# A change to a kernel

A Trainium2 kernel in raw Bass. Each change is traced through the code before it is run; then its result is given, and at the end why.

## The inputs

From the reference program:

~~~python
kernel_name = 'mk_adaln_ffn_d1_seqx_r4_611d1b'
_drawn_inputs = setup_inputs
def setup_inputs(seed: int=0):
    np.random.seed(seed)
    _w = jnp.asarray
    def _rec_inputs():
        import jax
        import jax.numpy as jnp
        _rk = jax.random.key(seed)
        x = -7.109e-05 + 0.9999 * jax.random.normal(jax.random.fold_in(_rk, 1), (64, 64, 1024), jnp.float32)
        _lenS = 64 - jax.random.randint(jax.random.fold_in(_rk, 7), (64,), 0, max(1, 64 // 4) + 1, jnp.int32)
        _lenS2 = 64 - jax.random.randint(jax.random.fold_in(_rk, 8), (64,), 0, max(1, 64 // 4) + 1, jnp.int32)
        itok_B_0_15 = jax.random.randint(jax.random.fold_in(_rk, 11), (64,), 0, 16, jnp.int32)
        return (x, itok_B_0_15)
    x, itok_B_0_15 = _rec_inputs()
    def _L0_cond_setup():
        import jax, jax.numpy as jnp
        import numpy as np
        NUM_CONDITIONS = 16
        IN_CH = 64
        OUT_CH = 64
        B = 64
        T = 1024
        key = jax.random.key(seed)
        k_x, k_w, k_c = jax.random.split(key, 3)
        x = jax.random.normal(k_x, (B, IN_CH, T), dtype=jnp.float32)
        bound = float(np.sqrt(6.0 / IN_CH))
        weights = jax.random.uniform(k_w, (NUM_CONDITIONS, IN_CH, OUT_CH), dtype=jnp.float32, minval=-bound, maxval=bound)
        condition = jax.random.randint(k_c, (B,), 0, NUM_CONDITIONS, dtype=jnp.int64)
        return {'x': x, 'weights': weights, 'condition': condition}
    _L0_cond_all = _L0_cond_setup()
    _L0_cond_in = {k: v for k, v in _L0_cond_all.items() if k in ('weights',)}
    del _L0_cond_all
    def _L0_ffn_setup():
        import jax, jax.numpy as jnp
        import numpy as np
        TOP_K = 2
        key = jax.random.key(seed)
        k0, k1, k2 = jax.random.split(key, 3)
        B, S, D, H, E = (4, 512, 1024, 1024, 8)
        sc = 1.0 / np.sqrt(D).astype(np.float32)
        x = jax.random.normal(k0, (B, S, D), dtype=jnp.float32)
        W_gate = jax.random.normal(k1, (D, E), dtype=jnp.float32) * sc
        b_gate = jnp.zeros((E,), dtype=jnp.float32)
        W_e = jax.random.normal(k2, (E, D, H), dtype=jnp.float32) * sc
        b_e = jnp.zeros((E, H), dtype=jnp.float32)
        return {'x': x, 'W_gate': W_gate, 'b_gate': b_gate, 'W_e': W_e, 'b_e': b_e}
    _L0_ffn_all = _L0_ffn_setup()
    _L0_ffn_in = {k: v for k, v in _L0_ffn_all.items() if k in ('W_gate', 'b_gate', 'W_e', 'b_e')}
    del _L0_ffn_all
    return {'x': x, 'itok_B_0_15': itok_B_0_15, 'L0_cond_weights': _L0_cond_in['weights'], 'L0_ffn_W_gate': _L0_ffn_in['W_gate'], 'L0_ffn_b_gate': _L0_ffn_in['b_gate'], 'L0_ffn_W_e': _L0_ffn_in['W_e'], 'L0_ffn_b_e': _L0_ffn_in['b_e']}
def setup_inputs(seed=0):
    import zlib
    import numpy as np
    out = dict(_drawn_inputs(seed))
    spreads = {'L0_ffn_b_gate': (0.0, 0.1), 'L0_ffn_b_e': (0.0, 0.1)}
    factors = {}
    for name, (base, spread) in spreads.items():
        noise = np.random.default_rng([zlib.crc32(name.encode()), seed]).standard_normal(out[name].shape)
        drawn = base * np.exp(spread * noise) if base else spread * noise
        out[name] = jnp.asarray(drawn.astype(out[name].dtype))
    for name, factor in factors.items():
        out[name] = (out[name] * factor).astype(out[name].dtype)
    return out
~~~

## The kernel

This version passes the check below. Parts that the changes do not touch are left out, as marked.

~~~python
from contextlib import ExitStack
import numpy as np
import concourse.bass as bass
from concourse import mybir
from concourse.alu_op_type import AluOpType as ALU
P = 128
F32, F32R, BF16 = mybir.dt.float32, mybir.dt.float32r, mybir.dt.bfloat16
I32, U32 = mybir.dt.int32, mybir.dt.uint32
ACTF = mybir.ActivationFunctionType
AX = mybir.AxisListType
BANK = 512
class Chain:
    def __init__(self, eng, sem):
        self.eng, self.sem, self.n = eng, sem, 0
    def __call__(self, ins):
        self.n += 1
        ins.then_inc(self.sem, 1)
        self.eng.wait_ge(self.sem, self.n)
def build(nc, x, itok, cond_w, gate_w, gate_b, exp_w, exp_b, out, y_dram, table):
    B, C, D = x.shape
    NCOND = cond_w.shape[0]
    E, _, H = exp_w.shape
    TOK = B * C
    PAIR = P // C
    KD = D // P
    NH = H // BANK
    NTILE = TOK // P
# ... lines 28 to 38 stand in the diff
    DQ = D // Q
    WARM = 40
    LAND = 16 * 2 * G
    RAW = 4
    HALF = RAW * H
    SURE = 2 * TOK // P
# ... lines 45 to 48 left out
    slots_by = table.rearrange("(i c a) o -> i c (a o)", i=R, a=Q)
    w_rows = exp_w.rearrange("e (k p) h -> (e k p) h", p=P)
    with ExitStack() as ctx:
        def sb(name, shape, dt=F32):
            return ctx.enter_context(nc.sbuf_tensor(name, shape, dt))
        def pb(name, shape, dt=F32):
            return ctx.enter_context(nc.psum_tensor(name, shape, dt))
        def sem(name):
            return ctx.enter_context(nc.semaphore(name))
        w_hi = sb("w_hi", [P, 4 * HALF], F32R)
        w_lo = sb("w_lo", [P, 4 * HALF], F32R)
        ys = sb("ys", [P, G, D])
        raw = sb("raw", [P, RAW, H])
        rows = sb("rows", [P, G, D])
        a_hi = sb("a_hi", [P, 2, D], F32R)
        a_lo = sb("a_lo", [P, 2, D], F32R)
        bias = sb("bias", [P, 2 * H])
# ... lines 66 to 69 left out
        first = sb("first", [P, EARLY], U32)
        first_to = sb("first_to", [P, EARLY], U32)
        behind = sb("behind", [P, EARLY])
        part_q = sb("part_q", [P, 1])
        part_n = sb("part_n", [P, 1])
        ident = sb("ident", [P, P])
        tile_e = sb("tile_e", [1, NL], I32)
# ... lines 77 to 104 stand in the diff
        cw = raw[:, 3, :].rearrange("p (n c) -> p n c", n=NCOND)
        bd = raw[:, 2, 0:G * P].rearrange("p (g c) -> p g c", g=G)
        ones_f = raw[:, 2, G * P:G * P + P]
        before = raw[:, 2, G * P + P:G * P + P + P // 2].bitcast(BF16)
        ones = raw[:, 2, G * P + P + P // 2:G * P + 2 * P].bitcast(BF16)
# ... lines 110 to 115 stand in the diff
            at = used[0]
            used[0] += n
            return words[0:parts, at:at + n]
        L = word(G * E).rearrange("p (g e) -> p g e", g=G)
        L2 = word(G * E).rearrange("p (g e) -> p g e", g=G)
        eq = word(G * E).rearrange("p (g e) -> p g e", g=G)
        oh = word(2 * G * E).rearrange("p (r g e) -> p r g e", r=2, g=G)
# ... lines 123 to 129 stand in the diff
        LT = words[0:2 * E, used[0]:used[0] + G * P]
        ge = ge_at.rearrange("p (t e) -> p t e", t=NL)
        assert used[0] - B + max(NL * (E - 1), B + G * P) <= COLS * Q
        lines = idx_row[:, :].bitcast(F32)
        sums = lines[0:1, 0:2 * NL].rearrange("p (r t) -> p r t", r=2)
        it_f = lines[0:1, 2 * NL:3 * NL]
        it_i = lines[0:1, 0:NL].bitcast(I32)
        halves = ge_at[:, 0:NL]
        assert 3 * NL <= COLS
        psO = [pb(f"psO{i}", [P, D]) for i in range(2)]
        psT = pb("psT", [P, KD, P])
# ... lines 141 to 144 left out
        def gate_side(w, g, s=None):
            at = w[:, (g % 2) * (G * D) + 2 * HALF:(g % 2 + 1) * (G * D) + 2 * HALF]
            at = at.rearrange("p (k c) -> p k c", k=KD)
            return at if s is None else at[:, :, s * P:(s + 1) * P]
        s_xin = [sem(f"s_xin{i}") for i in range(G)]
        s_xout = [sem(f"s_xout{i}") for i in range(G)]
        s_yout = [sem(f"s_yout{i}") for i in range(G)]
        s_raw0 = [sem(f"s_raw0{i}") for i in range(RAW)]
# ... lines 153 to 160 stand in the diff
        s_bd0, s_bd, s_y, s_yc = sem("s_bd0"), sem("s_bd"), sem("s_y"), sem("s_yc")
        s_t, s_thi, s_tc = sem("s_t"), sem("s_thi"), sem("s_tc")
        s_gw2, s_g, s_LT, s_u = sem("s_gw2"), sem("s_g"), sem("s_LT"), sem("s_u")
        s_mask, s_rank, s_rr, s_adr, s_sched = sem("s_mask"), sem("s_rank"), sem("s_rr"), sem("s_adr"), sem("s_sched")
        s_hi, s_split, s_bias = sem("s_hi"), sem("s_split"), sem("s_bias")
        s_un, s_to = sem("s_un"), sem("s_to")
        s_zt, s_ahi, s_alo, s_mm = sem("s_zt"), sem("s_ahi"), sem("s_alo"), sem("s_mm")
        s_bo, s_out, s_add = sem("s_bo"), sem("s_out"), sem("s_add")
        s_tab, s_idx, s_ixg, s_ixs, s_sp, s_step = (
            sem("s_tab"), sem("s_idx"), sem("s_ixg"), sem("s_ixs"), sem("s_sp"), sem("s_step"))
        STORES = range(1, NG - 1)
        left = [(0, 0), (0, 2)] + [(g, 0) for g in STORES] + [(NG - 1, 0), (NG - 1, 2)]
        assert 2 * len(left) + STORED * len(STORES) == NTILE
        SPLITS = {2: 0, 3: 2, 5: 4, 6: 6}
        def tile(i, c):
# ... lines 176 to 182 stand in the diff
                with eng.If(n > t):
                    do()
            return there
# ... lines 186 to 192 stand in the diff
                def load(n):
                    sp.dma_start(rows[:, n % G, :], x_rows[n * P:(n + 1) * P, :]).then_inc(s_xin[n % G], 16)
                def store(g, s):
                    sp.wait_ge(s_xin[s], g * 16 + 16)
                    n = g * G + s
                    sp.dma_start(out[n * P:(n + 1) * P, :], rows[:, s, :]).then_inc(s_xout[s], 16)
                def turn(g):
                    for s in range(G):
                        if g in STORES and s < STORED:
                            store(g, G - STORED + s)
                        sp.wait_ge(s_y, g * G + s + 1)
                        if g in STORES and s >= G - STORED:
                            sp.wait_ge(s_xout[s], (g - STORES[0] + 1) * 16)
# ... lines 206 to 212 left out
                def copy(c):
                    g, s = left[c]
                    if c >= 2:
                        sp.wait_ge(s_copy[c % 2], c // 2 * 16)
                    at = slice((g * G + s) * P, (g * G + s + 2) * P)
                    sp.dma_start(out[at, :], x_rows[at, :]).then_inc(s_copy[c % 2], 16)
                sp.dma_start(cond, itok).then_inc(s_cw, 16)
                for i in range(PAIR):
                    sp.dma_start(cw[C * i:C * (i + 1), :, :], cond_w.rearrange("n c d -> c n d")).then_inc(s_cw, 16)
                for s in range(G):
                    load(s)
                    if s == 0:
                        sp.dma_start(gb[:, :], gate_b.partition_broadcast(P)).then_inc(s_gb, 16)
                for g in range(NG - 1):
                    turn(g)
# ... lines 228 to 243 stand in the diff
                        sp.wait_ge(s_split, KD + k - RAW + 1)
                    load_chunk(1, k)
                with sp.Fori(2, E, 1) as e:
                    for k in range(KD):
                        sp.wait_ge(s_split, e * KD + (k - RAW + 1))
                        sp.sem_inc(s_sp, 1)
                        load_chunk(e, k)
                    sp.wait_ge(s_split, e * KD + 1)
                    sp.sem_inc(s_sp, 1)
                    load_bias(e)
                sp.wait_ge(s_bias, 16 * E)
            @block.gpsimd
            def _(pool):
# ... lines 257 to 274 left out
                def load_first(k):
# ... lines 276 to 279 left out
                    if k >= RAW:
                        pool.wait_ge(s_split, k - RAW + 1)
                    pool.dma_start(chunk[k % RAW], w_rows[k * P:(k + 1) * P, :]).then_inc(s_raw0[k % RAW], 16)
                def route(g):
                    pool.wait_ge(s_adr, g + 1)
                    for r in range(2):
                        for s in range(G):
                            n = g * G + s
                            pool.indirect_dma_start(
                                out=table, out_offset=bass.IndirectOffsetOnAxis(ap=adr[:, g, r, s:s + 1], axis=0),
                                in_=toks[:, n:n + 1], in_offset=None).then_inc(s_sc[g], 16)
                def early(t):
                    pool.wait_ge(s_first[max(0, t - 2)], 16 * Q)
                    upto = max(t + 2, NG - 4)
                    if t == 0:
                        pool.wait_ge(s_spare, 32)
# ... lines 296 to 307 stand in the diff
                    c = pool.value_load(tile_c[0:1, bass.ds(n, 1)], min_val=0, max_val=COLS - 1)
                    nc.gpsimd.tensor_copy(idx_g[:, slot:slot + 1, :], idx_all[:, bass.ds(c, 1), :]).then_inc(s_ixg, 1)
                    pool.wait_ge(s_ixg, n - (EARLY - 1))
                    pool.sem_inc(s_step, 1)
                    for a in range(Q):
                        pool.indirect_dma_start(
                            out=rows[:, slot, a * DQ:(a + 1) * DQ], out_offset=None, in_=y_parts,
                            in_offset=bass.IndirectOffsetOnAxis(ap=idx_g[:, slot, a:a + 1], axis=0)
                            ).then_inc(s_yg[slot], 16)
                def regather(t):
                    pool.wait_ge(s_zt, t[0] - (EARLY + 1))
                    gather(t)
                def scatter_early(t):
# ... lines 321 to 327 stand in the diff
                def scatter(t):
                    n, half, m = t
                    pool.wait_ge(s_add, n * 16)
                    c = pool.value_load(tile_c[0:1, bass.ds(n, 1)], min_val=0, max_val=COLS - 1)
                    nc.gpsimd.tensor_copy(idx_s[:, m:m + 1], idx_row[:, bass.ds(c, 1)]).then_inc(s_ixs, 1)
                    pool.wait_ge(s_ixs, n - (EARLY - 1))
                    pool.wait_ge(s_out, n + 1)
                    pool.sem_inc(s_step, 1)
                    pool.indirect_dma_start(
                        out=out, out_offset=bass.IndirectOffsetOnAxis(ap=idx_s[:, m:m + 1], axis=0),
                        in_=o_sb[m], in_offset=None, compute_op=ALU.add).then_inc(s_add, 16)
                for k in range(RAW):
                    load_first(k)
                route(0)
                route(1)
                for k in range(RAW, KD):
# ... lines 344 to 385 stand in the diff
                pool.wait_ge(s_add, pool.value_load(tiles_n[0:1, 0:1], min_val=SURE, max_val=NT) * 16)
            @block.tensor
            def _(pe):
                def product(n):
# ... lines 390 to 394 left out
                    for h in range(D // BANK):
                        last = nc.tensor.matmul(psO[s % 2][:, h * BANK:(h + 1) * BANK], bd[:, s, :],
                                                rows[:, s, h * BANK:(h + 1) * BANK], start=True, stop=True)
                    last.then_inc(s_y, 1)
                def transposes(n):
                    at = place(n)
                    if n < NTILE:
                        pe.wait_ge(s_yc, n + 1)
                    else:
                        pe.wait_ge(s_un, n - NTILE + 1)
                    for k in range(KD):
# ... lines 406 to 413 stand in the diff
                    if part == 0:
                        if g:
                            pe.wait_ge(s_LT, g)
                        pe.wait_ge(s_tc, (place(g * G + G - 1) + 1) * 2)
                    for k in range(part * (KD // 2), (part + 1) * (KD // 2)):
                        nc.tensor.matmul(psG[0:2 * E, :], wg2[:, k, :], gate_side(w_hi, g)[:, k, :],
                                         start=(k == 0), stop=False, skip_group_check=True)
                        last = nc.tensor.matmul(psG[0:E, :], wg2[:, k, 0:E], gate_side(w_lo, g)[:, k, :],
                                                start=False, stop=(k == KD - 1), skip_group_check=True)
                    if part == 1:
                        last.then_inc(s_g, 1)
                def unstack(g):
# ... lines 426 to 428 left out
                    for s in range(G):
                        at = sums_at.start + s * E
                        last = nc.tensor.matmul(psR[:, at:at + E], LT[:, s * P:(s + 1) * P], stack[:, :],
                                                start=True, stop=True)
                    last.then_inc(s_u, 1)
                def ranks(g):
# ... lines 435 to 437 left out
                    last = nc.tensor.matmul(psR[:, ranks_at], ones, seen[:, 0:G, :].rearrange("p g e -> p (g e)"),
                                            start=False, stop=True)
                    if g in FLOOR or g == NG - 1:
                        last = nc.tensor.matmul(psR[:, total_at], ones, seen[:, G, :], start=True, stop=True)
                    last.then_inc(s_rank, 1)
                def products(t, e, slot, hooks={}):
                    n, half, m = t
                    p = m % 2
                    for k in range(KD):
# ... lines 447 to 450 left out
                        for a, ws in ((a_hi, (w_hi, w_lo)), (a_lo, (w_hi,))):
                            for w in ws:
                                for h in range(NH):
                                    last = nc.tensor.matmul(
# ... lines 455 to 459 left out
                def early_products(t, hooks={}):
# ... lines 461 to 465 left out
                    pe.wait_ge(s_split, RAW)
                    products(tile(0, t), 0, 0, hooks)
                def all_products(t):
                    n, half, m = t
                    e = pe.value_load(tile_e[0:1, bass.ds(n, 1)], min_val=0, max_val=E - 1)
                    slot = pe.snap((e % 2) * (2 * HALF))
                    pe.wait_ge(s_alo, n - (EARLY - 1))
                    pe.wait_ge(s_split, e * KD + RAW)
                    pe.wait_ge(s_bo, n - 1)
                    products(t, e, slot)
                def turn(g):
                    for s in range(G):
# ... lines 478 to 486 stand in the diff
                        if s == 0 and g > 1:
# ... lines 488 to 493 stand in the diff
                product(0)
                product(1)
                transposes(0)
                pe.wait_ge(s_gw2, 1)
                for g in range(NG):
                    turn(g)
# ... lines 500 to 506 stand in the diff
                    early_products(t - 1)
# ... lines 508 to 520 stand in the diff
                    for kh in range(2):
                        act.dma_start(wg[kp * R:(kp + 1) * R, :, :].rearrange("p (q h) e -> p h q e", h=2)[:, kh],
                                      gate_w.rearrange("(h k q j) e -> k h j q e", h=2, k=Q, q=Q)[kp][kh]
# ... lines 524 to 531 left out
                def diagonal(s):
                    for i in range(PAIR):
                        c = act.snap(regs[s * PAIR + i], min_val=0, max_val=NCOND - 1)
                        at = slice(C * i, C * (i + 1))
                        nc.scalar.copy(bd[at, s, C * i:C * (i + 1)],
                                       cw[at, bass.ds(c, 1), :].rearrange("p o c -> p (o c)")).then_inc(s_bd, 1)
                def high(n):
                    g = n // G
                    if n < NTILE and g >= 2:
                        act.wait_ge(s_g, g - 1)
                    if n >= NTILE + 2:
                        act.wait_ge(s_mm, n - NTILE - 1)
                    for b in range(2):
                        act.wait_ge(s_t, place(n) * 2 + b + 1)
                        ks = slice(b * (KD // 2), (b + 1) * (KD // 2))
                        to = gate_side(w_hi, g, n % G) if n < NTILE else \
                            a_hi[:, n % 2, :].rearrange("p (k c) -> p k c", k=KD)
                        nc.scalar.copy(to[:, ks, :], psT[:, ks, :]).then_inc(s_thi, 1)
                def logits_out(g):
                    act.wait_ge(s_g, g + 1)
                    nc.scalar.copy(LT, psG[0:2 * E, :]).then_inc(s_LT, 1)
                def split_first(k):
                    act.wait_ge(s_raw0[k % RAW], (k // RAW + 1) * 16)
                    nc.scalar.copy(w_hi[:, k * H:(k + 1) * H], chunk[k % RAW]).then_inc(s_hi, 1)
                def split_hi(h):
                    for k in range(RAW):
                        at = ((h + 2) % 4) * HALF + k * H
                        act.wait_ge(s_raw[k], h * 16 + 16)
# ... lines 560 to 573 stand in the diff
                    for s in range(G):
                        n = g * G + s
                        act.wait_ge(s_y, n + 1)
                        if g:
                            act.wait_ge(s_yout[s], g * 16)
# ... lines 579 to 584 stand in the diff
                        act.dma_start(y_dram[P + n * P:P + (n + 1) * P, :], ys[:, s, :]).then_inc(s_yout[s], 16)
                        if s == G - 1 and g:
                            logits_out(g - 1)
                        if g < NG - 1:
# ... lines 589 to 596 stand in the diff
                                      allow_slow_non_contiguous=True).then_inc(s_first[c - 2], 16)
                def relu(t):
                    n, half, m = t
                    act.wait_ge(s_bo, n + 1)
                    nc.scalar.activation(o_sb[m], o_sb[m], ACTF.Relu, scale=0.5).then_inc(s_out, 1)
                def parts(t):
                    n, half, m = t
                    act.wait_ge(s_zt, n - (EARLY - 1))
                    act.wait_ge(s_mm, n - 1)
                    nc.scalar.copy(a_hi[:, m % 2, :], ys[:, m % 2, :]).then_inc(s_ahi, 1)
                conditions(0)
                for s in range(G):
# ... lines 609 to 639 stand in the diff
                    with act.While(lambda: act.snap(reg) < target):
                        split_hi(act.snap(reg))
                        act.reg_add(reg, reg, 1)
                def needed(n):
                    e = act.value_load(tile_e[0:1, bass.ds(n, 1)], min_val=0, max_val=E - 1)
                    split_to(act.snap(e * 2))
                def ahead(n):
                    to = act.value_load(tile_s[0:1, bass.ds(n, 1)], min_val=0, max_val=2 * E)
# ... lines 648 to 650 left out
                def step(i, c, run):
                    v = i * 4 + c
                    run(v, lambda: parts(tile(i, c)))
# ... lines 654 to 666 stand in the diff
                own = Chain(dve, s_dve)
                V = nc.vector
# ... lines 669 to 677 left out
                dve.wait_ge(s_gw, 2 * Q * 16)
# ... lines 679 to 684 left out
                def low(n):
                    g = n // G
                    if n >= NTILE + 2:
                        dve.wait_ge(s_mm, n - NTILE - 1)
                    for b in range(2):
                        ks = slice(b * (KD // 2), (b + 1) * (KD // 2))
                        dve.wait_ge(s_thi, place(n) * 2 + b + 1)
                        if n < NTILE:
                            to, part = gate_side(w_lo, g, n % G), gate_side(w_hi, g, n % G)
                        else:
                            to = a_lo[:, n % 2, :].rearrange("p (k c) -> p k c", k=KD)
                            part = a_hi[:, n % 2, :].rearrange("p (k c) -> p k c", k=KD)
                        V.tensor_tensor(to[:, ks, :], psT[:, ks, :], part[:, ks, :], ALU.subtract).then_inc(s_tc, 1)
# ... lines 698 to 701 left out
                def split_lo(h):
                    for k in range(RAW):
                        at = ((h + 2) % 4) * HALF + k * H
# ... lines 705 to 711 left out
                def choose(g, r):
                    src = (L, L2)[r]
# ... lines 714 to 727 left out
                def slots(g):
# ... lines 729 to 745 left out
                    if g in FLOOR:
# ... lines 747 to 749 left out
                        own(V.tensor_tensor(seen[:, G, 0:1], seen[:, G, 0:1], short_i[:, :], ALU.add))
                def turn(g):
# ... lines 752 to 760 stand in the diff
                    logits(g - 1)
                    choose(g - 1, 0)
                    if g < NG - 1:
                        low(g * G + G)
# ... lines 765 to 794 left out
                def to_out(to, src, empty):
                    own(V.tensor_scalar(empty, src, float(P), float(TOK + P), ALU.is_lt, ALU.mult))
                    own(V.scalar_tensor_tensor(to, src, -float(P), empty, ALU.add, ALU.add))
                def finish(t, e):
                    n, half, m = t
# ... lines 800 to 803 left out
                def finish_early(t):
                    if t >= OS:
                        dve.wait_ge(s_add, (t - OS + 1) * 16)
                    elif t >= 2:
                        dve.wait_ge(s_yout[t], 16 * NG)
                    finish(tile(0, t), 0)
                def turn_rows(t):
                    n, half, m = t
                    p = m % 2
                    dve.wait_ge(s_yg[p], turns(t) * (Q * 16))
                    V.transpose(ys[:, p, :].rearrange("p (k a i) -> p k a i", k=KD, a=Q),
                                rows[:, p, :].rearrange("p (a k j) -> p k a j", k=KD, a=Q)).then_inc(s_zt, 1)
                def returned(t):
                    dve.wait_ge(s_alo, t[0] - (EARLY + 1))
                    turn_rows(t)
                def parts(t):
                    n, half, m = t
                    p = m % 2
                    dve.wait_ge(s_ahi, n - (EARLY - 1))
                    V.tensor_tensor(a_lo[:, p, :], ys[:, p, :], a_hi[:, p, :], ALU.subtract).then_inc(s_alo, 1)
                for n in range(G + 1):
                    low(n)
                dve.wait_ge(s_gb, 16)
# ... lines 827 to 835 stand in the diff
                choose(NG - 1, 1)
                masks()
                slots(NG - 1)
                schedule()
                finish_early(0)
# ... lines 841 to 849 stand in the diff
                    at = slice(q * R, (q + 1) * R)
                    own(V.tensor_copy(idx_row[at, :], idx_all[at, :, q]))
                dve.wait_ge(s_yout[OS - 1], 16 * NG)
# ... lines 853 to 863 stand in the diff
                    with dve.While(lambda: dve.snap(reg) < target):
                        split_lo(dve.snap(reg))
                        dve.reg_add(reg, reg, 1)
                def needed(n):
                    e = dve.value_load(tile_e[0:1, bass.ds(n, 1)], min_val=0, max_val=E - 1)
# ... lines 869 to 879 left out
                def step(i, c, run):
                    v = i * 4 + c
                    run(v, lambda: parts(tile(i, c)))
# ... lines 883 to 901 stand in the diff
    import numpy as _np
    import concourse.bacc as _bacc
# ... lines 904 to 917 left out
    y_dram = nc.dram_tensor("y_rows", (tokens + P, features), F32).ap()
    table = nc.dram_tensor("slot_table", (experts * tokens, 1), U32).ap()
# ... lines 920 to 922 left out
~~~

## The check

Each version is built for the chip and then run in the instruction-level simulator with its race detector on. The run must end, and the outputs must be finite and agree with the reference within bounds. A version can fail by a data race, a semaphore race, a deadlock, NaN or inf, wrong values, a read of memory that it has not written, or a refusal by the build. The simulator fills memory that was never written with NaN and refuses most reads of bytes that still belong to an earlier tile.

## Change 1, to the kernel above

~~~diff
--- before.py
+++ after.py
@@ -28,11 +28,11 @@
     G = 4
     NG = NTILE // G
     STORED = 2
-    EARLY = 5
-    FLOOR = {NG - 5: EARLY - 2, NG - 4: EARLY - 1, NG - 3: EARLY}
+    EARLY = 6
+    FLOOR = {NG - 5: EARLY - 3, NG - 4: EARLY - 2, NG - 3: EARLY - 1, NG - 2: EARLY}
     TPE = TOK // P
     NT = 2 * TOK // P + E - 1 + EARLY
-    NL = NT + 4
+    NL = NT + 7
     COLS = E * TPE
     Q = 4
     R = P // Q
@@ -77,28 +77,13 @@
         tile_s = sb("tile_s", [1, NL], I32)
         tile_c = sb("tile_c", [1, NL], I32)
         tiles_n = sb("tiles_n", [1, 1], I32)
-        gb = sb("gb", [P, E])
+        wg2 = sb("wg2", [P, KD, 2 * E], F32R)
         stack = sb("stack", [2 * E, E])
-        rev = sb("rev", [P, E])
-        rev_i = sb("rev_i", [P, E], I32)
         toks = sb("toks", [P, NTILE], U32)
-        top = sb("top", [P, G])
-        w12 = sb("w12", [P, 2, G])
         mask = sb("mask", [P, G, E], BF16)
         seen = sb("seen", [P, G + 1, E], BF16)
-        rank_f = sb("rank_f", [P, 2, G])
-        rank = sb("rank", [P, 2, G], I32)
-        rank_tile = sb("rank_tile", [P, 2, G], I32)
-        rank_row = sb("rank_row", [P, 2, G], I32)
-        col = sb("col", [P, 2, G])
         short = sb("short", [P, 1])
         short_i = sb("short_i", [P, 1], I32)
-        cnt_f = sb("cnt_f", [1, E])
-        cnt_i = sb("cnt_i", [1, E], I32)
-        ntile_i = sb("ntile_i", [1, E], I32)
-        ntile = sb("ntile", [1, E])
-        prefix = sb("prefix", [1, 2, 2 * E])
-        jump = sb("jump", [1, E])
         warm = sb("warm", [1, 2])
         turned = ys
         o_sb = [rows[:, 2, :], rows[:, 3, :], ys[:, 2, :], ys[:, 3, :]]
@@ -110,6 +95,27 @@
         spare = raw[0:R, 1, :].bitcast(U32)
         zero = bias[:, H:2 * H]
         chunk = [raw[:, 0, :], raw[:, 1, :], bias[:, 0:H], bias[:, H:2 * H]]
+        taken = [G * P + 2 * P]
+        def small(n):
+            at = taken[0]
+            taken[0] += n
+            return raw[:, 2, at:at + n]
+        gb = small(E)
+        rev = small(E)
+        rev_i = small(E).bitcast(I32)
+        top = small(G)
+        w12 = small(2 * G).rearrange("p (r s) -> p r s", r=2)
+        rank_f = small(2 * G).rearrange("p (r s) -> p r s", r=2)
+        rank = small(2 * G).bitcast(I32).rearrange("p (r s) -> p r s", r=2)
+        rank_tile = small(2 * G).bitcast(I32).rearrange("p (r s) -> p r s", r=2)
+        rank_row = small(2 * G).bitcast(I32).rearrange("p (r s) -> p r s", r=2)
+        col = small(2 * G).rearrange("p (r s) -> p r s", r=2)
+        cnt_f = small(E)[0:1]
+        cnt_i = small(E)[0:1].bitcast(I32)
+        ntile_i = small(E)[0:1].bitcast(I32)
+        ntile = small(E)[0:1]
+        prefix = small(4 * E)[0:1].rearrange("p (r e) -> p r e", r=2)
+        jump = small(E)[0:1]
         words = idx_all[:, :, :].rearrange("p c a -> p (c a)").bitcast(F32)
         used = [0]
         def word(n, parts=P):
@@ -123,7 +129,6 @@
         picked_at = word(2 * G * E)
         picked = picked_at.rearrange("p (r g e) -> p r g e", r=2, g=G)
         wg = picked_at.rearrange("p (k e) -> p k e", e=E)
-        wg2 = a_hi[:, 1, 0:2 * KD * E].rearrange("p (k e) -> p k e", e=2 * E)
         adr = word(NG * 2 * G).bitcast(U32).rearrange("p (g r s) -> p g r s", g=NG, r=2)
         ge_at = words[0:1, used[0]:used[0] + NL * (E - 1)]
         cond = word(B, parts=1).bitcast(I32)
@@ -153,8 +158,8 @@
         s_raw = [sem(f"s_raw{i}") for i in range(RAW)]
         s_copy = [sem(f"s_copy{i}") for i in range(2)]
         s_sc = [sem(f"s_sc{i}") for i in range(NG)]
-        s_first = [sem(f"s_first{i}") for i in range(3)]
-        s_yx = [sem(f"s_yx{i}") for i in range(2)]
+        s_first = [sem(f"s_first{i}") for i in range(4)]
+        s_yx = [sem(f"s_yx{i}") for i in range(4)]
         s_yg = [sem(f"s_yg{i}") for i in range(2)]
         s_cw, s_gw, s_gb = sem("s_cw"), sem("s_gw"), sem("s_gb")
         s_fill, s_spare, s_const, s_clr, s_dve = sem("s_fill"), sem("s_spare"), sem("s_const"), sem("s_clr"), sem("s_dve")
@@ -176,7 +181,7 @@
             return i * 4 + c, i * 2 + c // 2, c % 4
         def turns(t):
             n, half, m = t
-            return half - (1 if m % 2 else 2)
+            return half - (EARLY // 2 - 1)
         def guard(eng):
             n = eng.value_load(tiles_n[0:1, 0:1], min_val=SURE, max_val=NT)
             def there(t, do):
@@ -186,7 +191,9 @@
         def always(t, do):
             do()
         def place(n):
-            return {NTILE - 1: NTILE, NTILE: NTILE - 1}.get(n, n)
+            return {NTILE: NTILE - 2, NTILE - 2: NTILE - 1, NTILE + 1: NTILE, NTILE - 1: NTILE + 1}.get(n, n)
+        fetched = [raw[:, 0, :], raw[:, 1, :]] + [rows[:, t % 2, :] for t in range(2, EARLY)]
+        unfolded = [bias[:, 0:H], bias[:, H:2 * H]] + [ys[:, t % 2, :] for t in range(2, EARLY)]
         with nc.Block() as block:
             @block.sync
             def _(sp):
@@ -228,16 +235,21 @@
                 for g in range(NG - 4):
                     sp.wait_ge(s_sc[g], LAND)
                 for a in range(Q):
-                    sp.dma_start(first[a * R:(a + 1) * R, 0:EARLY - 2], slots_by[:, 0:EARLY - 2, a],
+                    sp.dma_start(first[a * R:(a + 1) * R, 0:EARLY - 3], slots_by[:, 0:EARLY - 3, a],
                                  allow_slow_non_contiguous=True).then_inc(s_first[0], 16)
-                sp.wait_ge(s_split, KD)
+                copy(0)
+                copy(1)
+                sp.wait_ge(s_t, 2 * (place(NTILE) + 1))
                 load_bias(0)
-                for c in range(len(left)):
+                for c in range(2, len(left)):
                     copy(c)
+                sp.wait_ge(s_t, 2 * (place(NTILE + 1) + 1))
                 sp.wait_ge(s_bias, 16)
                 load_bias(1)
+                sp.wait_ge(s_un, 2)
                 sp.wait_ge(s_y, NTILE)
                 sp.wait_ge(s_rank, NG)
+                sp.wait_ge(s_sched, 1)
                 sp.wait_ge(s_bd, NTILE * PAIR)
                 for k in range(KD):
                     if k >= RAW:
@@ -296,12 +308,14 @@
                     for s in range(G):
                         pool.wait_ge(s_yout[s], 16 * upto)
                     if t < 2:
-                        pool.wait_ge(s_y, NTILE - G + t + 1)
+                        pool.wait_ge(s_split, RAW + t + 1)
+                    elif t < 4:
+                        pool.wait_ge(s_y, NTILE - G + t - 1)
                     else:
                         pool.wait_ge(s_un, t - 1)
                     pool.indirect_dma_start(
-                        out=rows[:, t % 2, :], out_offset=None, in_=y_dram[0:P + upto * G * P, :],
-                        in_offset=bass.IndirectOffsetOnAxis(ap=first[:, t:t + 1], axis=0)).then_inc(s_yx[t % 2], 16)
+                        out=fetched[t], out_offset=None, in_=y_dram[0:P + upto * G * P, :],
+                        in_offset=bass.IndirectOffsetOnAxis(ap=first[:, t:t + 1], axis=0)).then_inc(s_yx[t if t < 2 else 2 + t % 2], 16)
                 def gather(t):
                     n, half, m = t
                     slot = m % 2
@@ -321,7 +335,7 @@
                     if t:
                         pool.wait_ge(s_add, t * 16)
                     pool.wait_ge(s_out, t + 1)
-                    pool.wait_ge(s_to, 1 if t < EARLY - 2 else 2)
+                    pool.wait_ge(s_to, 1 if t < EARLY - 3 else 2)
                     pool.indirect_dma_start(
                         out=out, out_offset=bass.IndirectOffsetOnAxis(ap=first_to[:, t:t + 1], axis=0),
                         in_=o_sb[t % OS], in_offset=None, compute_op=ALU.add).then_inc(s_add, 16)
@@ -344,42 +358,38 @@
                     load_first(k)
                 route(2)
                 route(3)
-                route(4)
                 early(0)
                 early(1)
+                route(4)
+                early(2)
                 route(5)
-                early(2)
+                early(3)
                 route(6)
-                early(3)
+                early(4)
                 route(7)
-                early(4)
+                early(5)
                 for j in range(2):
                     pool.wait_ge(s_copy[j], (len(left) + 1 - j) // 2 * 16)
                 for s in range(G - STORED, G):
                     pool.wait_ge(s_xout[s], 16 * len(STORES))
                 scatter_early(0)
+                pool.wait_ge(s_idx, 1)
+                pool.wait_ge(s_un, EARLY - 1)
+                gather(tile(0, EARLY))
                 scatter_early(1)
-                pool.wait_ge(s_idx, 1)
-                for t in (EARLY, EARLY + 1):
-                    pool.wait_ge(s_un, t - 1)
-                    gather(tile(0, t))
-                scatter_early(2)
-                regather(tile(0, 7))
-                scatter_early(3)
-                regather(tile(0, 8))
-                scatter_early(4)
-                regather(tile(0, 9))
-                scatter(tile(0, 5))
-                regather(tile(0, 10))
-                scatter(tile(0, 6))
-                regather(tile(0, 11))
-                scatter(tile(0, 7))
+                pool.wait_ge(s_un, EARLY)
+                gather(tile(0, EARLY + 1))
+                for t in range(2, EARLY):
+                    scatter_early(t)
+                    regather(tile(0, t + 6))
+                scatter(tile(0, EARLY))
+                scatter(tile(0, EARLY + 1))
                 with pool.Fori(2, (SURE - 4) // 4, 1) as i:
                     for c in range(4):
                         regather(tile(i, c + 4))
                         scatter(tile(i, c))
                 there = guard(pool)
-                with pool.Fori((SURE - 4) // 4, NT // 4, 1) as i:
+                with pool.Fori((SURE - 4) // 4, (NT + 3) // 4, 1) as i:
                     for c in range(4):
                         there(i * 4 + c + 4, lambda: regather(tile(i, c + 4)))
                         there(i * 4 + c, lambda: scatter(tile(i, c)))
@@ -406,8 +416,8 @@
                         b = k // (KD // 2)
                         if at and k % (KD // 2) == 0:
                             pe.wait_ge(s_tc, (at - 1) * 2 + b + 1)
-                        s = n % G if n < NTILE else n % 2
-                        last = nc.tensor.transpose(psT[:, k, :], ys[:, s, k * P:(k + 1) * P], ident[:, :])
+                        src = ys[:, n % G, :] if n < NTILE else unfolded[n - NTILE]
+                        last = nc.tensor.transpose(psT[:, k, :], src[:, k * P:(k + 1) * P], ident[:, :])
                         if k % (KD // 2) == KD // 2 - 1:
                             last.then_inc(s_t, 1)
                 def gate(g, part):
@@ -478,9 +488,7 @@
                         n = g * G + s
                         if n + 2 < NTILE:
                             product(n + 2)
-                        if n == NTILE - 2:
-                            transposes(NTILE)
-                        if n + 1 < NTILE:
+                        if n + 1 < NTILE - 2:
                             transposes(n + 1)
                         if s in (0, 1) and g:
                             gate(g - 1, s)
@@ -488,6 +496,9 @@
                             ranks(g - 2)
                         if s == 2 and g:
                             unstack(g - 1)
+                        if NTILE - 2 <= n + 1 < NTILE:
+                            transposes(n + 3)
+                            transposes(n + 1)
                 pe.wait_ge(s_const, 1)
                 for _ in range(WARM):
                     nc.tensor.matmul(psO[0][:, 0:P], ones, before, start=True, stop=True)
@@ -500,7 +511,6 @@
                 gate(NG - 1, 0)
                 gate(NG - 1, 1)
                 ranks(NG - 2)
-                transposes(NTILE + 1)
                 early_products(0, {1: lambda: unstack(NG - 1), 5: lambda: ranks(NG - 1)})
                 for t in range(2, EARLY):
                     transposes(NTILE + t)
@@ -508,13 +518,14 @@
                 early_products(EARLY - 1)
                 pe.wait_ge(s_sched, 1)
                 all_products(tile(0, EARLY))
-                with pe.Fori(1, SURE // 4 - 1, 1) as i:
+                all_products(tile(0, EARLY + 1))
+                with pe.Fori(2, SURE // 4, 1) as i:
                     for c in range(4):
-                        all_products(tile(i, c + 2))
+                        all_products(tile(i, c))
                 there = guard(pe)
-                with pe.Fori(SURE // 4 - 1, (NT + 2) // 4, 1) as i:
+                with pe.Fori(SURE // 4, (NT + 3) // 4, 1) as i:
                     for c in range(4):
-                        there(i * 4 + c + 2, lambda: all_products(tile(i, c + 2)))
+                        there(i * 4 + c, lambda: all_products(tile(i, c)))
             @block.scalar
             def _(act):
                 for kp in range(Q):
@@ -560,14 +571,16 @@
                         nc.scalar.copy(w_hi[:, bass.ds(at, H)], raw[:, k, :]).then_inc(s_hi, 1)
                 def unfold(t):
                     p = t % 2
-                    act.wait_ge(s_yx[p], 16 * (t // 2 + 1))
+                    act.wait_ge(s_yx[t if t < 2 else 2 + p], 16 * (1 if t < 2 else t // 2))
                     if t < 2:
+                        act.wait_ge(s_split, KD)
+                    elif t < 4:
                         act.wait_ge(s_yout[p], 16 * NG)
-                        act.wait_ge(s_t, 2 * (NTILE - G + t + 1))
+                        act.wait_ge(s_t, 2 * (place(NTILE - G + p) + 1))
                     else:
                         act.wait_ge(s_t, 2 * (place(NTILE + t - 2) + 1))
-                    nc.scalar.copy(ys[:, p, :].rearrange("p (k q j) -> p k q j", q=Q, k=KD),
-                                   rows[:, p, :].rearrange("p (q k j) -> p k q j", q=Q, k=KD)).then_inc(s_un, 1)
+                    nc.scalar.copy(unfolded[t].rearrange("p (k q j) -> p k q j", q=Q, k=KD),
+                                   fetched[t].rearrange("p (q k j) -> p k q j", q=Q, k=KD)).then_inc(s_un, 1)
                 def turn(g):
                     if g < NG - 1:
                         conditions(g + 1)
@@ -579,6 +592,8 @@
                         nc.scalar.copy(ys[:, s, :].rearrange("p (q k j) -> p q k j", q=Q, k=KD),
                                        psO[s % 2][:, :].rearrange("p (k q j) -> p q k j", q=Q, k=KD)
                                        ).then_inc(s_yc, 1)
+                        if n == NTILE - 1:
+                            high(NTILE)
                         if n:
                             high(n - 1)
                         act.wait_ge(s_yc, n + 1)
@@ -589,8 +604,8 @@
                             diagonal(s)
                         if g in SPLITS and s in (1, 2):
                             split_first(SPLITS[g] + s - 1)
-                        if n == NTILE - 2:
-                            unfold(0)
+                        if n >= NTILE - 2:
+                            unfold(n - (NTILE - 2))
                 def read_first(c):
                     for a in range(Q):
                         act.dma_start(first[a * R:(a + 1) * R, c:c + 1], slots_by[:, c:c + 1, a],
@@ -609,31 +624,34 @@
                     diagonal(s)
                 for g in range(NG):
                     turn(g)
-                high(NTILE)
+                high(NTILE + 1)
                 high(NTILE - 1)
-                unfold(1)
                 logits_out(NG - 1)
-                high(NTILE + 1)
                 act.wait_ge(s_sc[4], LAND)
                 read_first(3)
                 unfold(2)
-                relu(tile(0, 0))
-                high(NTILE + 2)
                 act.wait_ge(s_sc[5], LAND)
                 read_first(4)
+                high(NTILE + 2)
+                relu(tile(0, 0))
                 unfold(3)
+                act.wait_ge(s_sc[6], LAND)
+                read_first(5)
+                high(NTILE + 3)
                 relu(tile(0, 1))
-                high(NTILE + 3)
+                unfold(4)
                 for g in range(NG):
                     act.wait_ge(s_sc[g], LAND)
                 act.wait_ge(s_sched, 1)
                 for q in range(Q):
                     act.dma_start(idx_all[q * R:(q + 1) * R, :, :].rearrange("p c a -> p (c a)"),
                                   slots_at).then_inc(s_tab, 16)
-                unfold(4)
+                high(NTILE + 4)
                 relu(tile(0, 2))
-                high(NTILE + 4)
+                unfold(5)
+                high(NTILE + 5)
                 relu(tile(0, 3))
+                relu(tile(0, 4))
                 reg = act.alloc_register("split_a")
                 act.reg_mov(reg, 0)
                 def split_to(target):
@@ -654,13 +672,14 @@
                     run(v - 1, lambda: (needed(v - 1), relu(tile(i, c - 1))))
                     run(v, lambda: ahead(v))
                 step(0, EARLY, always)
-                with act.Fori(1, SURE // 4 - 1, 1) as i:
+                step(0, EARLY + 1, always)
+                with act.Fori(2, SURE // 4 - 1, 1) as i:
                     for c in range(4):
-                        step(i, c + 2, always)
+                        step(i, c, always)
                 there = guard(act)
-                with act.Fori(SURE // 4 - 1, (NT + 2) // 4, 1) as i:
+                with act.Fori(SURE // 4 - 1, (NT + 4) // 4, 1) as i:
                     for c in range(4):
-                        step(i, c + 2, there)
+                        step(i, c, there)
                 split_to(2 * (E - 1))
             @block.vector
             def _(dve):
@@ -752,9 +771,11 @@
                     low(g * G + 1)
                     if g > 1:
                         slots(g - 2)
+                    if g == NG - 1:
+                        low(NTILE)
                     low(g * G + 2)
                     if g == NG - 1:
-                        low(NTILE)
+                        low(NTILE + 1)
                     low(g * G + 3)
                     if g in SPLITS:
                         split_first(SPLITS[g])
@@ -827,9 +848,8 @@
                 for g in range(1, NG):
                     turn(g)
                 slots(NG - 2)
-                low(NTILE + 1)
                 dve.wait_ge(s_first[0], 16 * Q)
-                to_out(first_to[:, 0:EARLY - 2], first[:, 0:EARLY - 2], behind[:, 0:EARLY - 2])
+                to_out(first_to[:, 0:EARLY - 3], first[:, 0:EARLY - 3], behind[:, 0:EARLY - 3])
                 dve.sem_inc(s_to, 1)
                 logits(NG - 1)
                 choose(NG - 1, 0)
@@ -841,9 +861,11 @@
                 low(NTILE + 2)
                 finish_early(1)
                 low(NTILE + 3)
+                finish_early(2)
+                low(NTILE + 4)
                 for c in range(3, EARLY):
                     dve.wait_ge(s_first[c - 2], 16 * Q)
-                to_out(first_to[:, EARLY - 2:EARLY], first[:, EARLY - 2:EARLY], behind[:, EARLY - 2:EARLY])
+                to_out(first_to[:, EARLY - 3:EARLY], first[:, EARLY - 3:EARLY], behind[:, EARLY - 3:EARLY])
                 dve.sem_inc(s_to, 1)
                 dve.wait_ge(s_tab, Q * 16)
                 for q in range(Q):
@@ -853,11 +875,10 @@
                 to_out(idx_row[:, :], idx_row[:, :], o_sb[OS - 1][:, 0:COLS])
                 own(V.tensor_scalar(idx_all[:, :, :], idx_all[:, :, :], float(Q), part_q[:, :], ALU.mult, ALU.add))
                 dve.sem_inc(s_idx, 1)
-                finish_early(2)
-                low(NTILE + 4)
-                dve.wait_ge(s_yout[1], 16 * NG)
+                finish_early(3)
+                low(NTILE + 5)
                 turn_rows(tile(0, EARLY))
-                finish_early(3)
+                finish_early(4)
                 reg = dve.alloc_register("split_v")
                 dve.reg_mov(reg, 0)
                 def split_to(target):
@@ -883,19 +904,19 @@
                     run(v + 1, lambda: returned(tile(i, c + 1)))
                     run(v - 1, lambda: finish_last(tile(i, c - 1)))
                     run(v, lambda: ahead(v))
-                dve.wait_ge(s_yout[0], 16 * NG)
                 dve.wait_ge(s_g, NG)
                 parts(tile(0, EARLY))
                 turn_rows(tile(0, EARLY + 1))
                 finish_last(tile(0, EARLY - 1))
                 ahead(EARLY)
-                with dve.Fori(1, SURE // 4 - 1, 1) as i:
+                step(0, EARLY + 1, always)
+                with dve.Fori(2, SURE // 4 - 1, 1) as i:
                     for c in range(4):
-                        step(i, c + 2, always)
+                        step(i, c, always)
                 there = guard(dve)
-                with dve.Fori(SURE // 4 - 1, (NT + 2) // 4, 1) as i:
+                with dve.Fori(SURE // 4 - 1, (NT + 4) // 4, 1) as i:
                     for c in range(4):
-                        step(i, c + 2, there)
+                        step(i, c, there)
                 split_to(2 * (E - 1))
 _INS = ["x", "itok_B_0_15", "L0_cond_weights", "L0_ffn_W_gate", "L0_ffn_b_gate", "L0_ffn_W_e", "L0_ffn_b_e"]
 def kernel(**inputs):
~~~

### Trace

1. The hunks in order.
 - EARLY becomes 6, FLOOR {3:3, 4:4, 5:5, 6:6}, NT 77, NL 84.
 - `wg2` becomes a tensor. Sixteen small tensors become slices of `raw[:, 2]`.
 - `s_first` and `s_yx` have 4 entries each. `turns`, `place`, `fetched` and `unfolded` change.
 - SP: `first` takes 3 columns, bias loads wait on `s_t`, and chunk loads wait on `s_un` and `s_sched`.
 - Pool: waits and targets of `early`, route order, gathers and loop bounds.
 - PE: transpose 32 moves up within turn 7, transpose 33 moves into it, and loops shift.
 - ACT and DVE: new orders of `unfold`, `high`, `low`, `relu` and `finish_early`, and new loops.

2. Space. `wg2` adds 8*16*4 = 512 B. The three `tile_*` tensors add 48 B and the three `first`-type tensors 12 B, 572 B in all. The removed tensors free 592 B, so nothing grows. `small` starts at 768, where `ones` ends, and takes 148 words to 916, below 1024. The asserts: 3*84 = 252 <= 256. `used[0]-B` is 32*3+64+64+64 = 288, and 288+588 = 876 <= 1024. Both hold.

3. Who overwrites the small slices? `load_chunk(1, 2)` is the first in the printed lines. SP first waits for `s_y` 32, `s_rank` 8 and the new `s_sched` 1. `slots(7)` and `schedule()` are the last printed users of the ranks and counts. `gb` and `rev` belong to `logits` and `choose`, which run earlier. The setup lines for `raw[:, 2]` are left out.

4. Order on psT. PE in turn 7 issues 29, 32, 30, 33, 31. `place` gives 29, 30, 31, 32, 33. ACT does high(29), then at n=31 high(32) and high(30), then high(33) and high(31). DVE does low(29), low(32), low(30), low(33), low(31). All three agree. `gate(7,0)` waits for `s_tc` (33+1)*2 = 68, which covers 28 to 31.

5. Does turn 7 deadlock? PE at s=1 issues product(31) and gate(6,1), then transposes(32) waits for `s_un` 1. ACT reaches unfold(0) at n=30, needing product(30), high(29), `s_yx[0]` 16 and `s_split` 8. Chunks 6 and 7 are split in turn 6. early(0) needs route(3), whose slots(3) runs in DVE turn 5, plus `s_split` 5. None needs transpose 32. At s=2 `unstack(6)` waits for `s_LT` 7. ACT gives it after high(32) and high(30), both transposed at s=1; transpose 30 needs low(32), which follows slots(5), and ranks(5) ran at s=0. Then unfold(1) gives `s_un` 2 for transpose 33. The chain closes.

6. Buffers of tiles 0 and 1. `fetched[0]` is `raw[:,0]`, last holding chunk 4, and early(0) waits for `s_split` 5. `fetched[1]` is `raw[:,1]`, chunk 5, and early(1) waits for 6. `unfolded[0..1]` are the bias halves, chunks 6 and 7, behind `s_split` 8. load_bias(0) overwrites the first half after `s_t` 62 = 2*(30+1), which is transpose 32 complete. load_bias(1) waits for 66 = 2*(32+1), transpose 33. load_chunk(1,0) waits for `s_un` 2. Each reuse is ordered.

7. Tiles 2 to 5. early(2) writes `rows[:,0]` after `s_y` 29, which is product 28. early(3) waits for 30. Stores read only row slots 2 and 3. early(4) waits for `s_un` 3 and early(5) for 4. unfold(2) and unfold(3) write `ys` after `s_yout` 128 and `s_t` 58 and 60. unfold(4) and unfold(5) wait for transposes 34 and 35. Could one `s_yx` wait be met by two gathers? Tiles 2 and 4 share entry 2, but gather 4 starts after unfold(2) consumed 16. Tiles 3 and 5 do likewise.

8. Routing floor. Groups 3, 4, 5 and 6 fix 3, 4, 5 and 6 tiles. `upto` for t=0..5 is 4,4,4,5,6,7, so tile 5 reads only groups 0 to 6. `read_first(5)` waits for `s_sc[6]` and increments `s_first[3]`, the entry early(5) reads. FLOOR now has 6, so ranks(6) writes `total_at`; slots(6) precedes masks of group 7, as consecutive floors already did. The wait lines in `ranks` are left out.

9. Tail order. Pool: early(2), route(5), early(3), route(6), early(4), route(7), early(5). ACT waits `s_sc[4]`, unfold(2), `s_sc[5]`, high(34), relu(0), unfold(3), `s_sc[6]`. Each wait names a route issued after an early whose conditions are already met. high(34) needs `s_mm` 1; products(0) contains `ranks(7)`, whose masks DVE makes after `s_first[0]` and `s_u` 8. high(36) sits behind `s_sc[7]`: route(7) needs slots(7), which DVE passed before finish_early(0). DVE waits for `s_first[3]` after low(36), and ACT has issued that read before unfold(4). No cycle appears.

10. Later part of the tail. finish_early(2) needs `s_mm` 3, and transposes(35) before it needs unfold(3), low(34). finish_early(3) needs `s_mm` 4, reached before transposes(37). finish_early(4) needs `s_add` 16, and scatter_early(0) comes before every new gather. ACT relu(4) follows, and step 6 takes relu(5), matching `finish_last(5)`.

11. Removed DVE waits on `s_yout[0]` and `[1]`: `turn_rows(6)` writes `ys[:,0]` after low(36), which rests on ACT's unfold(2) wait. `turn_rows(7)` follows low(37) in the same way.

12. Slots after the switch. `turns(6)` = 3-2 = 1, `turns(7)` = 1, `turns(8)` = 2. gather(6) waits for `s_un` 5, so `rows[:,0]` from tile 4 is read; gather(7) waits for 6. regather(8) waits for `s_zt` 1. parts(6) waits for `s_mm` 5, tile 4 done. `idx_g` is reused only after the transposed gather, so it is settled.

13. Coverage. Pool gathers 6, 7, 8..11, then 12..63, then guarded 64..83. It scatters 0..7, 8..59, 60..79. PE runs 6, 7, 8..63, then 64..79. ACT and DVE step 6, 7, 8..59, then 60..79, so relu and finish reach 76 even for 77 tiles. `tile_c` index 83 is inside 84. For c=0, `tile(i,-1)` gives n=4i-1, m=3. The guarded bodies fit.

14. `wg2` out of `a_hi[:,1]` is what lets high(33) write there before gate(7). The moved name has its own storage, so PE reads it intact. PSUM sharing is unchanged: the Trainium skill's PSUM page has `first_mm` clear bits of its bank and quadrants, and the new `total_at` start comes after the rank group of the same call.

15. Weighing. The riskiest new accesses are bias and `raw` as landing space; `s_split`, `s_t`, `s_un` and `s_sched` close them. What remains is in left-out setup and `schedule` lines. The forecast is a pass.

Verdict before the run: it passes the check (chance of passing: 80 in 100).

### Result

The version passed the check. It also gave the right result on a Trainium2 chip.

## Why change 1 passed

A near version failed with a semaphore race:

~~~text
SemaphoreRace: Activation (I-5794) waits for semaphore $134 s_yx0 >= 16, which can be met by Pool (I-458) (incremented it to 16) and also by Pool (I-501) (incremented it to 32): on hardware the wait may pass after either.
~~~

From that version to this one:

~~~diff
--- before.py
+++ after.py
@@ -160,5 +160,5 @@
         s_sc = [sem(f"s_sc{i}") for i in range(NG)]
         s_first = [sem(f"s_first{i}") for i in range(4)]
-        s_yx = [sem(f"s_yx{i}") for i in range(2)]
+        s_yx = [sem(f"s_yx{i}") for i in range(4)]
         s_yg = [sem(f"s_yg{i}") for i in range(2)]
         s_cw, s_gw, s_gb = sem("s_cw"), sem("s_gw"), sem("s_gb")
@@ -316,5 +316,5 @@
                     pool.indirect_dma_start(
                         out=fetched[t], out_offset=None, in_=y_dram[0:P + upto * G * P, :],
-                        in_offset=bass.IndirectOffsetOnAxis(ap=first[:, t:t + 1], axis=0)).then_inc(s_yx[t % 2], 16)
+                        in_offset=bass.IndirectOffsetOnAxis(ap=first[:, t:t + 1], axis=0)).then_inc(s_yx[t if t < 2 else 2 + t % 2], 16)
                 def gather(t):
                     n, half, m = t
@@ -417,6 +417,6 @@
                         if at and k % (KD // 2) == 0:
                             pe.wait_ge(s_tc, (at - 1) * 2 + b + 1)
-                        s = n % G if n < NTILE else n % 2
-                        last = nc.tensor.transpose(psT[:, k, :], ys[:, s, k * P:(k + 1) * P], ident[:, :])
+                        src = ys[:, n % G, :] if n < NTILE else unfolded[n - NTILE]
+                        last = nc.tensor.transpose(psT[:, k, :], src[:, k * P:(k + 1) * P], ident[:, :])
                         if k % (KD // 2) == KD // 2 - 1:
                             last.then_inc(s_t, 1)
@@ -572,5 +572,5 @@
                 def unfold(t):
                     p = t % 2
-                    act.wait_ge(s_yx[p], 16 * (t // 2 + 1))
+                    act.wait_ge(s_yx[t if t < 2 else 2 + p], 16 * (1 if t < 2 else t // 2))
                     if t < 2:
                         act.wait_ge(s_split, KD)
~~~

The riskiest place is the completion count of the early gathers. Gather 2 no longer waits for the first unfold. The kernel before the change had `pool.wait_ge(s_un, t - 1)` for tile 2, so `s_un >= 1` ordered its increment after ACT's wait for gather 0. Now tiles 2 and 3 wait for `s_y` instead, at `NTILE - G + t - 1` = 29 and 30, besides `s_first` and `s_yout`. For tile 2 none of these follows `unfold(0)`: `s_first[0]` comes from SP. For tile 3, `s_first[1]` comes from ACT's `read_first(3)`, issued after the wait of `unfold(1)`, so its increment is still ordered. ACT reaches `unfold(0)` only at n = 30 of its last turn, after waiting for `s_y` 31. Gather 2 can therefore be issued before ACT's wait for gather 0 passes, and nothing orders its increment after gather 0's.

The near version counted gathers 0, 2 and 4 on `s_yx[0]`. Its message shows ACT's `s_yx0 >= 16` met by Pool I-458 (to 16) or Pool I-501 (to 32). These are likely `early(0)` and `early(2)`.

This version uses `s_yx[t if t < 2 else 2 + t % 2]`. Entries 0 and 1 each receive one gather. The diff also makes the PE transposes read `unfolded[n - NTILE]`; the near version read `ys` for tiles 0 and 1, which `unfold` had put in the bias halves, a separate fault that the message does not report. Entry 2 serves tiles 2 and 4, entry 3 tiles 3 and 5. `early(4)` and `early(5)` wait for `s_un` 3 and 4, which follow the waits of `unfold(2)` and `unfold(3)`.

The rule is in the message. The Trainium skill's DMA page adds that two DMAs in flight on one semaphore can fill the count before the first has landed.

The trace in hindsight. Step 7 decided it: it asked whether one `s_yx` wait could be met by two gathers and closed tiles 2/4 and 3/5 by `s_un` 3 and 4, which recount correctly. It did not say that gather 2 can now run ahead of `unfold(0)` and of gather 0's increment, the reason why entry 0 must not be shared with it. Steps 3, 8, 9 and 10 rested partly on left-out lines: the users of the small slices, the waits in `ranks`, the `s_u` 8 wait before the masks, and the `s_mm` waits in `finish`. The result settles, for the checked run, the doubts over setup and `schedule`.

To carry over. When a gather's wait for its predecessor's consumer is replaced by an earlier condition, check whether both gathers still increment one semaphore, and whether the second increment is ordered after the wait for the first or after the first increment.
